# A change to a kernel

A Trainium2 kernel in Tile for eight cores. Each change is traced through the code before it is run; then its result is given, and at the end why.

## The inputs

The reference program's inputs, by name, type and shape, before any split over the cores:

~~~text
L0_attn_x: bfloat16 [8, 512, 128]
L0_ffn_gate_weight: bfloat16 [64, 128]
L0_ffn_e_bias: bfloat16 [64]
L0_ffn_w1: bfloat16 [64, 64, 128]
L0_ffn_w2: bfloat16 [64, 128, 64]
L0_ffn_w3: bfloat16 [64, 64, 128]
L0_ffn_shared_gate: bfloat16 [128, 128]
L0_ffn_shared_up: bfloat16 [128, 128]
L0_ffn_shared_down: bfloat16 [128, 128]
~~~

## The kernel

This version passes the check below.

~~~python
import ml_dtypes
import numpy as np
import concourse.bass as bass
from concourse import mybir
BF = mybir.dt.bfloat16
FP16 = mybir.dt.float16
F32 = mybir.dt.float32
ACT = mybir.ActivationFunctionType
ALU = mybir.AluOpType
AX = mybir.AxisListType
GROUPS = [list(range(8))]
def input_shard_spec():
    a = ("core_a", "core_b", "hbm")
    return {
        "L0_attn_x": (a, None, None),
        "L0_ffn_w1": (a, None, None),
        "L0_ffn_w2": (a, None, None),
        "L0_ffn_w3": (a, None, None),
    }
def kernel(tc, ins, outs):
    nc = tc.nc
    x, gate, ebias = ins["L0_attn_x"], ins["L0_ffn_gate_weight"], ins["L0_ffn_e_bias"]
    w1, w2, w3 = ins["L0_ffn_w1"], ins["L0_ffn_w2"], ins["L0_ffn_w3"]
    sg, su, sd = ins["L0_ffn_shared_gate"], ins["L0_ffn_shared_up"], ins["L0_ffn_shared_down"]
    out = outs[0]
    bf = ml_dtypes.bfloat16
    ident = np.eye(128, dtype=np.float32)
    p = np.arange(128)
    before = (p[:, None] < p[None, :]).astype(np.float32)
    cb_np = np.concatenate([before] * 3 + [before + ident] * 4, axis=1).astype(bf)
    tiny = np.broadcast_to(-(np.arange(64) + 1) * 1e-20, (128, 64)).astype(np.float32)
    hmask = (p[:, None] // 8 == np.arange(16)[None, :]).astype(np.float32)
    ca_np = np.concatenate([ident.astype(bf), hmask.view(bf), hmask.astype(bf)], axis=1)
    cf_np = np.concatenate([tiny, ident], axis=1).astype(np.float32)
    lt_np = -(np.arange(9)[None, :] < np.arange(8)[:, None]).astype(np.float32)
    lt_np[:, 8] = 128.5
    ca_d = nc.inline_tensor(ca_np, name="ca_tab")
    cb_d = nc.inline_tensor(cb_np, name="cb_tab")
    cf_d = nc.inline_tensor(cf_np, name="cf_tab")
    lt_d = nc.inline_tensor(lt_np, name="lt_tab")
    wk_d = [nc.dram_tensor(f"wk_dram{t}", [2, 32, 256], BF) for t in range(2)]
    xh_d = nc.dram_tensor("xh_dram", [16, 512, 8], BF)
    from contextlib import ExitStack
    BANK = 2048
    with ExitStack() as es:
        cp = es.enter_context(tc.sbuf_pool(name="const", bufs=1))
        wp = es.enter_context(tc.sbuf_pool(name="work", bufs=2))
        fb = es.enter_context(tc.sbuf_pool(name="fb", bufs=1))
        pp = es.enter_context(tc.psum_pool(name="pp", bufs=1))
        def ptile(shape, dt, tag, bank, bufs=1):
            return pp.tile(shape, dt, name=tag, tag=tag, offset=bank * BANK, bufs=bufs)
        def rt(shape, dt=F32):
            return ptile(shape, dt, f"rt{flip[0]}", 7 - flip[0])
        flip = [0]
        nmh = cp.tile([128, 1], F32, name="nmh")
        nc.gpsimd.memset(nmh[:], -0.5)
        euler = cp.tile([128, 1], F32, name="euler")
        nc.gpsimd.memset(euler[:], float(np.e))
        zero = cp.tile([128, 512], BF, name="zero")
        nc.vector.memset(zero[:], 0.0)
        def warm(n, width=512):
            pz = ptile([128, 512], F32, "po", 6)
            for _ in range(n):
                nc.tensor.matmul(pz[:, 0:width], zero[:, 0:128], zero[:, 0:width], start=True, stop=True)
        ones = cp.tile([128, 1], BF, name="ones")
        nc.gpsimd.memset(ones[:], 1.0)
        mean_w = cp.tile([128, 1], BF, name="mean_w")
        nc.gpsimd.memset(mean_w[:], 1.0 / 512)
        xm = cp.tile([128, 4, 16, 128], BF, name="xm")
        nc.vector.memset(xm[:, 0, 8:16], 0.0)
        nc.vector.memset(xm[:, 1], 0.0)
        nc.gpsimd.memset(xm[:, 2:4], 0.0)
        warm(5)
        ca = cp.tile([128, 176], BF, name="ca")
        nc.scalar.dma_start(out=ca[:], in_=ca_d[:, :])
        x_sb = cp.tile([128, 4, 128], BF, name="x_sb")
        nc.sync.dma_start(out=x_sb[:], in_=x[0].rearrange("(p k) d -> p k d", k=4))
        cf = cp.tile([128, 192], F32, name="cf")
        nc.sync.dma_start(out=cf[:], in_=cf_d[:, :])
        idb = ca[:, 0:128]
        hmb = ca[:, 160:176]
        hm = ca[:, 128:160].bitcast(F32)
        tiny_t, idf = cf[:, 0:64], cf[:, 64:192]
        graw = cp.tile([64, 128], BF, name="graw")
        nc.sync.dma_start(out=graw[:], in_=gate[:, :])
        w13raw = cp.tile([128, 2, 4, 128], BF, name="w13raw")
        w2raw = cp.tile([128, 8, 64], BF, name="w2raw")
        nc.sync.dma_start(out=w13raw[:, 0], in_=w1.rearrange("e f h -> (e f) h").rearrange("(q p) h -> p q h", p=128))
        nc.sync.dma_start(out=w13raw[:, 1], in_=w3.rearrange("e f h -> (e f) h").rearrange("(q p) h -> p q h", p=128))
        nc.sync.dma_start(out=w2raw[:], in_=w2.rearrange("e h f -> h e f"))
        xT = cp.tile([128, 512], BF, name="xT")
        pts2 = [ptile([128, 256], BF, "tt", 4, 2) for _ in range(2)]
        for k in range(4):
            nc.tensor.transpose(pts2[k // 2][:, (k % 2) * 128 : (k % 2 + 1) * 128], x_sb[:, k], idb)
        pmu = rt([128, 1])
        for k in range(4):
            nc.tensor.matmul(pmu[:], x_sb[:, k], mean_w[:], start=(k == 0), stop=(k == 3))
        nc.vector.tensor_copy(xT[:, 0:256], pts2[0][:])
        nc.scalar.copy(xT[:, 256:512], pts2[1][:])
        wbc = cp.tile([128, 2, 32, 256], BF, name="wbc")
        spare = wbc[:].rearrange("p t j c -> p (t j c)").rearrange("p (a b) -> p a b", b=512)
        xsq = spare[:, 31]
        def mask(eng, s, h):
            eng.tensor_scalar(xm[:, s, h], xT[:, s * 128 : (s + 1) * 128], hm[:, h : h + 1], None, ALU.mult)
        for h in list(range(8, 16)) + list(range(8)):
            s0 = 0 if h >= 8 else 1
            nc.sync.dma_start(
                out=xm[8 * h : 8 * h + 8, s0:4, h],
                in_=xT[8 * h : 8 * h + 8, s0 * 128 : 512].rearrange("p (s t) -> p s t", t=128),
            )
        eb_b = cp.tile([128, 64], BF, name="eb_b")
        nc.sync.dma_start(out=eb_b[:], in_=ebias[:].unsqueeze(0).broadcast_to([128, 64]))
        sraw = cp.tile([128, 3, 128], BF, name="sraw")
        nc.sync.dma_start(out=sraw[:, 0], in_=sg[:, :])
        nc.sync.dma_start(out=sraw[:, 1], in_=su[:, :])
        nc.sync.dma_start(out=sraw[:, 2], in_=sd[:, :])
        cb = cp.tile([128, 896], BF, name="cb")
        nc.sync.dma_start(out=cb[:], in_=cb_d[:, 0:896])
        ust = cb[:, 0:896]
        pid = nc.sync.partition_id()
        lt = cp.tile([64, 9], F32, name="lt")
        nc.sync.dma_start(out=lt[:], in_=lt_d[bass.ds(pid, 1), :].broadcast_to([64, 9]))
        for h in range(2):
            mask(nc.vector, 0, h)
        warm(1)
        musum = cp.tile([128, 1], F32, name="musum")
        muf = cp.tile([128, 16], F32, name="muf")
        mub = cp.tile([128, 2, 16], BF, name="mub")
        nc.scalar.copy(musum[:], pmu[:])
        nc.vector.tensor_scalar(muf[:], hm, musum[:], None, ALU.mult)
        nc.vector.tensor_copy(mub[:, 0], muf[:])
        nc.vector.tensor_tensor(mub[:, 1], muf[:], mub[:, 0], ALU.subtract)
        mu2 = cp.tile([128, 16], BF, name="mu2")
        nc.gpsimd.tensor_tensor(mu2[:], mub[:, 0], mub[:, 0], ALU.mult)
        nc.gpsimd.tensor_tensor(xsq, xT[:], xT[:], ALU.mult)
        for h in range(2, 8):
            mask(nc.vector, 0, h)
        scr = spare[:, 24:30].bitcast(F32).rearrange("p (c a) b -> p c (a b)", a=2)
        sco, prd, slow = scr[:, 0], scr[:, 1], scr[:, 2].rearrange("p (s d) -> p s d", s=4)
        bad = cp.tile([128, 64], BF, name="bad")
        badr = cp.tile([128, 1], BF, name="badr")
        c156 = cp.tile([128, 128], BF, name="c156")
        nc.gpsimd.memset(c156[:], 156.0)
        flag = cp.tile([128, 1], mybir.dt.int32, name="flag")
        nc.gpsimd.memset(slow, 0.0)
        mone = cp.tile([128, 1], F32, name="mone")
        nc.gpsimd.memset(mone[:], -1.0)
        def range_check(pnrm):
            for k in range(4):
                nc.tensor.matmul(pnrm[:, k], xsq[:, k * 128 : (k + 1) * 128], hmb, start=True, stop=False)
                nc.tensor.matmul(pnrm[:, k], c156[:], mu2[:], start=False, stop=True)
            nc.vector.tensor_scalar(bad[:], pnrm[:].rearrange("p k h -> p (k h)"), 75.0, 0.0, ALU.is_gt, ALU.add, accum_out=badr[:])
        def range_flag():
            pf = b7[0][:, 128:129]
            nc.tensor.matmul(pf, c156[:], badr[:], start=True, stop=True)
            nc.vector.tensor_copy(flag[:], pf)
        def slow_attention():
            rv = nc.gpsimd.value_load(flag[0:1, 0:1], min_val=0, max_val=156 * 128 * 64)
            with tc.If(rv > 0):
                g = nc.gpsimd
                kb = spare[:, 0:8].rearrange("p a (b d) -> p (a b) d", d=8)
                kc = spare[:, 8:24].bitcast(F32).rearrange("p (d a) b -> p d (a b)", a=2)
                def tree(v, n, op):
                    while n > 1:
                        n //= 2
                        if op == ALU.add:
                            g.tensor_tensor(v[..., 0:n], v[..., 0:n], v[..., n : 2 * n], ALU.add)
                        else:
                            g.tensor_tensor(v[..., 0:n], v[..., 0:n], v[..., n : 2 * n], ALU.subtract)
                            g.tensor_scalar(v[..., 0:n], v[..., 0:n], 0.0, None, ALU.max)
                            g.tensor_tensor(v[..., 0:n], v[..., 0:n], v[..., n : 2 * n], ALU.add)
                g.dma_start(out=xh_d.rearrange("h (k p) d -> p k h d", p=128)[:, 0], in_=x_sb[:, 0].rearrange("p (h d) -> p h d", d=8))
                for k in range(1, 4):
                    g.dma_start(out=xh_d.rearrange("h (k p) d -> p k h d", p=128)[:, k], in_=x_sb[:, k].rearrange("p (h d) -> p h d", d=8))
                for h in range(16):
                    g.dma_start(out=kb, in_=xh_d[h : h + 1].broadcast_to([128, 512, 8]))
                    km = fb.tile([128, 8], F32, name="km")
                    g.tensor_copy(kc, kb.rearrange("p k d -> p d k"))
                    tree(kc, 512, ALU.add)
                    g.tensor_scalar(km[:], kc[:, :, 0], 1.0 / 512, None, ALU.mult)
                    g.tensor_tensor(kc, kb.rearrange("p k d -> p d k"), km[:].unsqueeze(2).broadcast_to([128, 8, 512]), ALU.subtract)
                    q = fb.tile([128, 8], F32, name="q")
                    o8 = fb.tile([128, 8], F32, name="o8")
                    for s in range(4):
                        g.tensor_tensor(q[:], x_sb[:, s, h * 8 : h * 8 + 8], km[:], ALU.subtract)
                        g.tensor_scalar(sco, kc[:, 0], q[:, 0:1], None, ALU.mult)
                        for d in range(1, 8):
                            g.tensor_scalar(prd, kc[:, d], q[:, d : d + 1], None, ALU.mult)
                            g.tensor_tensor(sco, sco, prd, ALU.add)
                        g.tensor_copy(prd, sco)
                        tree(prd, 512, ALU.max)
                        g.tensor_scalar(sco, sco, prd[:, 0:1], -87.0, ALU.subtract, ALU.max)
                        g.tensor_tensor(sco, euler[:].broadcast_to([128, 512]), sco, ALU.pow)
                        for d in range(8):
                            g.tensor_tensor(prd, sco, kb[:, :, d], ALU.mult)
                            tree(prd, 512, ALU.add)
                            g.tensor_copy(o8[:, d : d + 1], prd[:, 0:1])
                        tree(sco, 512, ALU.add)
                        g.tensor_tensor(sco[:, 0:1], sco[:, 0:1], mone[:], ALU.pow)
                        g.tensor_scalar(slow[:, s, h * 8 : h * 8 + 8], o8[:], sco[:, 0:1], None, ALU.mult)
        V = cp.tile([128, 64, 9], FP16, name="V")
        ck = cp.tile([128, 64], F32, name="ck")
        PE = {mybir.EngineType.PE}
        b6, b7 = [], []
        def prep_values():
            b7.append(rt([128, 512]))
            pkey = b7[0][:, 0:64].rearrange("p (k h) -> p k h", k=4)
            for k in range(4):
                for c in range(2):
                    nc.tensor.matmul(pkey[:, k], xT[:, k * 128 : (k + 1) * 128], mub[:, c], start=(c == 0), stop=(c == 1))
            transposed_w(0)
            nc.scalar.activation(ck[:], pkey[:].rearrange("p k h -> p (k h)"), ACT.Exp, scale=-1.0)
        def transposed_w(m):
            if m == 0:
                b6.append(ptile([128, 2, 512], BF, "rt1", 6))
            for q in range(4):
                nc.tensor.transpose(b6[0][:, m, q * 128 : (q + 1) * 128], w13raw[:, m, q], idb)
            nc.vector.tensor_copy(wmine[:, m], b6[0][:, m])
        def prep_more_values():
            transposed_w(1)
            pnrm = ptile([128, 4, 16], F32, "tt", 4, 2)
            range_check(pnrm)
            nc.vector.tensor_copy(V[:, :, 8], ck[:])
            nc.vector.tensor_tensor(
                V[:, :, 0:8],
                x_sb[:].rearrange("p k (h d) -> p (k h) d", d=8),
                ck[:].unsqueeze(2).broadcast_to([128, 64, 8]),
                ALU.mult,
            )
        wmine = cp.tile([128, 3, 512], BF, name="wmine")
        wall = cp.tile([128, 8, 3, 512], BF, name="wall")
        sT = cp.tile([128, 3, 128], BF, name="sT")
        gT = cp.tile([128, 64], F32, name="gT")
        ebp = cp.tile([128, 64], F32, name="ebp")
        def prep_weights():
            ptw = b7[0][:, 256:512].bitcast(BF)
            for q in range(4):
                src = w2raw[:].rearrange("p e f -> p (e f)")[:, q * 128 : (q + 1) * 128]
                nc.tensor.transpose(ptw[:, q * 128 : (q + 1) * 128], src, idb)
                if q == 1:
                    yield
            yield
            nc.vector.tensor_copy(wmine[:, 2], ptw[:])
            yield
            with tc.collective(replica_groups=GROUPS, shared_outs=[wall[:]], sems=1) as cc:
                (recv,) = cc.sems
                cc.remote_dma_broadcast_einops(
                    wall[:].rearrange("p r m f -> p r (m f)"),
                    wmine[:].rearrange("p m f -> p (m f)"),
                    remote_sem=recv,
                    repeat="R p f -> S p R f",
                )
                yield
                yield from prep_shared()
                cc.wait_inc(recv, 16, acquire=[wall[:]])
            yield
        def prep_shared():
            b6.append(ptile([128, 512], F32, "rt1", 6))
            pts = b6[1][:, 256:512].bitcast(BF)
            for m in range(3):
                nc.tensor.transpose(pts[:, m * 128 : (m + 1) * 128], sraw[:, m], idb)
            nc.tensor.transpose(pts[:, 384:448], graw[:], idb[0:64, 0:64])
            yield
            nc.vector.tensor_copy(gT[:], pts[:, 384:448])
            nc.vector.tensor_scalar(ebp[:], eb_b[:], 0.5, None, ALU.add)
            yield
            nc.vector.tensor_copy(sT[:], pts[:, 0:384].rearrange("p (a b) -> p a b", a=3))
            yield
        x1 = cp.tile([128, 4, 128], F32, name="x1")
        x1T = cp.tile([128, 512], BF, name="x1T")
        Msel = cp.tile([128, 4, 64], BF, name="Msel")
        wTs = cp.tile([64, 512], F32, name="wTs")
        estash = cp.tile([128, 6, 16, 128], BF, name="estash")
        stash_ix = {(1, 0): 0, (2, 0): 1, (3, 0): 2, (2, 1): 3, (3, 1): 4, (3, 2): 5}
        def ln_stats(src):
            st = wp.tile([128, 6], F32, name="st")
            nc.vector.bn_stats(st[:], src)
            return ln_rest(st)
        def ln_rest(st):
            mv = wp.tile([128, 2], F32, name="mv", bufs=3)
            nc.vector.bn_aggr(mv[:], st[:])
            ve = wp.tile([128, 1], F32, name="ve")
            rs = wp.tile([128, 1], F32, name="rs", bufs=3)
            nc.gpsimd.tensor_scalar(ve[:], mv[:, 1:2], 1.0, 1e-5, ALU.mult, ALU.add)
            nc.gpsimd.tensor_tensor(rs[:], ve[:], nmh[:], ALU.pow)
            return mv, rs
        def layernorm(dst, src):
            mv, rs = ln_stats(src)
            nc.vector.tensor_scalar(dst, src, mv[:, 0:1], rs[:], ALU.subtract, ALU.mult)
        units = [(s_, h0, nh) for s_, nh in ((0, 2), (1, 2), (2, 4), (3, 8)) for h0 in range(0, 16, nh)]
        def scores(s, h0, nh):
            nk = 4 - s
            w = nh * 128
            if (s, h0) == (0, 0):
                spans = [(0, 2, ptile([128, 512], F32, "gu0", 0)), (2, 4, ptile([128, 512], F32, "gu1", 1))]
            else:
                spans = [(0, nk, ptile([128, 1024], F32, "S", 0, 2))]
            es_t = wp.tile([128, 1024], BF, name="es_t", bufs=5)
            for j0, j1, ps in spans:
                for jj in range(j0, j1):
                    for c in range(0, w, 512):
                        c1 = min(w, c + 512)
                        nc.tensor.matmul(
                            ps[:, (jj - j0) * w + c : (jj - j0) * w + c1],
                            xT[:, (s + jj) * 128 : (s + jj + 1) * 128],
                            xm[:, s, h0 : h0 + nh].rearrange("p h t -> p (h t)")[:, c:c1],
                            start=True,
                            stop=True,
                        )
                nc.scalar.activation(es_t[:, j0 * w : j1 * w], ps[:, 0 : (j1 - j0) * w], ACT.Exp)
            return es_t
        def keep_transposed(s, h0, nh, es_t):
            nk = 4 - s
            if nk == 1:
                return
            ptt = ptile([128, nk - 1, nh, 128], BF, "tt", 4, 2)
            for jj in range(1, nk):
                for i in range(nh):
                    nc.tensor.transpose(ptt[:, jj - 1, i], es_t[:, (jj * nh + i) * 128 : (jj * nh + i + 1) * 128], idb)
            i0 = stash_ix[(s + 1, s)]
            nc.vector.tensor_copy(estash[:, i0 : i0 + nk - 1, h0 : h0 + nh], ptt[:])
        def pv(s, h0, nh, es_t, po, i0=0, i1=None):
            for i in range(i0, i1 or nh):
                h = h0 + i
                for j in range(4):
                    lhs = (
                        es_t[:, ((j - s) * nh + i) * 128 : ((j - s) * nh + i + 1) * 128]
                        if j >= s
                        else estash[:, stash_ix[(s, j)], h]
                    )
                    nc.tensor.matmul(po[:, h], lhs, V[:, j * 16 + h], start=(j == 0), stop=(j == 3))
        def route(s, po):
            rc = wp.tile([128, 16], F32, name="rc")
            nc.vector.reciprocal(rc[:], po[:, :, 8])
            yield None
            att = wp.tile([128, 128], F32, name="att")
            nc.vector.tensor_tensor(
                att[:].rearrange("p (h d) -> p h d", d=8),
                po[:, :, 0:8],
                rc[:].unsqueeze(2).broadcast_to([128, 16, 8]),
                ALU.mult,
            )
            yield None
            nc.vector.copy_predicated(att[:], flag[:].broadcast_to([128, 128]), slow[:, s])
            yield 0
            ys = wp.tile([128, 128], F32, name="ys", bufs=3)
            nc.vector.tensor_tensor(ys[:], att[:], x_sb[:, s], ALU.add)
            yield None
            st = wp.tile([128, 6], F32, name="st")
            nc.vector.bn_stats(st[:], ys[:])
            yield None
            mv, rs = ln_rest(st)
            yield 1
            nc.vector.tensor_scalar(x1[:, s], ys[:], mv[:, 0:1], rs[:], ALU.subtract, ALU.mult)
            yield 2
            p1 = ptile([128, 128], F32, "gu1", 1) if s == 1 else b6[1][:, 0:128] if s == 0 else rt([128, 128])
            nc.tensor.transpose(p1[:], x1[:, s], idf)
            yield 3
            x1Tf = wp.tile([128, 128], F32, name="x1Tf")
            if s == 1:
                nc.vector.tensor_copy(x1T[:, 128:256], p1[:])
                nc.vector.tensor_copy(x1Tf[:], p1[:])
            else:
                nc.scalar.copy(x1Tf[:], p1[:])
            if s == 0:
                nc.scalar.copy(x1T[:, 0:128], p1[:])
            yield 4
            pl = ptile([128, 64], F32, "gu3", 3) if s == 1 else b6[1][:, 128:192] if s == 0 else rt([128, 64])
            nc.tensor.matmul(pl[:], x1Tf[:], gT[:], start=True, stop=True)
            th = wp.tile([128, 64], F32, name="th", bufs=4)
            nc.scalar.activation(th[:], pl[:], ACT.Tanh, scale=0.5)
            yield 5
            sc = wp.tile([128, 64], F32, name="sc", bufs=4)
            nc.gpsimd.tensor_scalar(sc[:], th[:], 0.5, 0.5, ALU.mult, ALU.add)
            sfc = wp.tile([128, 64], F32, name="sfc", bufs=3)
            nc.vector.scalar_tensor_tensor(sfc[:], th[:], 0.5, ebp[:], ALU.mult, ALU.add)
            yield None
            m8 = wp.tile([128, 8, 8], F32, name="m8")
            for gidx in range(8):
                nc.vector.max(m8[:, gidx], sfc[:, gidx * 8 : (gidx + 1) * 8])
                yield None
            gs = wp.tile([128, 8], F32, name="gs")
            nc.vector.tensor_tensor(gs[:], m8[:, :, 0], m8[:, :, 1], ALU.add)
            yield None
            gm = wp.tile([128, 8], F32, name="gm")
            nc.vector.max(gm[:], gs[:])
            yield 6
            tmp = wp.tile([128, 64], F32, name="tmp", bufs=4)
            nc.vector.scalar_tensor_tensor(
                tmp[:].rearrange("p (a b) -> p a b", b=8),
                gs[:].unsqueeze(2).broadcast_to([128, 8, 8]),
                gm[:, 3:4],
                sfc[:].rearrange("p (a b) -> p a b", b=8),
                ALU.is_ge,
                ALU.mult,
            )
            yield None
            nc.vector.tensor_tensor(tmp[:], tmp[:], tiny_t, ALU.add)
            yield None
            t8 = wp.tile([128, 8], F32, name="t8", bufs=4)
            nc.vector.max(t8[:], tmp[:])
            yield None
            nc.vector.tensor_scalar(Msel[:, s], tmp[:], t8[:, 7:8], None, ALU.is_ge)
            yield 7
            wu = wp.tile([128, 64], F32, name="wu", bufs=4)
            den = wp.tile([128, 1], F32, name="den", bufs=4)
            nc.vector.scalar_tensor_tensor(wu[:], tmp[:], t8[:, 7:8], sc[:], ALU.is_ge, ALU.mult, accum_out=den[:])
            yield None
            nc.vector.tensor_scalar(den[:], den[:], 1e-20, 0.4, ALU.add, ALU.mult)
            yield None
            nc.vector.reciprocal(den[:], den[:])
            yield None
            (nc.gpsimd if s == 0 else nc.vector).tensor_scalar(wu[:], wu[:], den[:], None, ALU.mult)
            yield 8
            if s < 2:
                pwt[s] = rt([64, 2 * s + 1, 128])
            pw = pwt[0][:, 0] if s == 0 else pwt[1][:, s - 1]
            nc.tensor.transpose(pw, wu[:], idf)
            if s >= 2:
                nc.gpsimd.tensor_copy(x1T[:, s * 128 : (s + 1) * 128], x1Tf[:])
            yield 9
            if s < 2:
                nc.scalar.copy(wTs[:, s * 128 : (s + 1) * 128], pw)
            elif s == 3:
                nc.vector.tensor_copy(wTs[:, 256:512], pwt[1][:, 1:3].rearrange("p a b -> p (a b)"))
            yield 10
        def seq(order):
            for b in map(int, order.replace(" ", "")):
                flip[0] = 1 if b in (0, 3) and done[b] < 7 else 0
                got = next(R[b])
                if got is not None:
                    done[b] = got
        done = {}
        pwt = {}
        prs = cp.tile([128, 17, 2, 512], BF, name="prs")
        def wtile(j, m):
            return sT[:, m] if j == 32 else wall[:, j // 4, m, (j % 4) * 128 : (j % 4 + 1) * 128]
        ffn_units = [(q, t) for t in range(2) for q in range(17)]
        gu = {}
        def ffn_mm(k, fill=0):
            q, t = ffn_units[k]
            tok = slice(256 * t, 256 * t + 256)
            n = 2 if q < 16 else 1
            pair = []
            for m in range(2):
                bank = (4 + k % 2 if k < 15 else 4 + (k - 13) % 3 if k < 27 else 4 + (k + 1) % 2) if m == 0 else k % 4 if k < 26 else (k - 26) % 3
                pm = ptile([128, 2, 256], F32, f"gu{bank}", bank)
                for _ in range(fill * m):
                    nc.tensor.matmul(pm[:].rearrange("p a b -> p (a b)"), zero[:, 0:128], zero[:], start=True, stop=True)
                for i in range(n):
                    nc.tensor.matmul(pm[:, i], wtile(2 * q + i, m), x1T[:, tok], start=True, stop=True)
                pair.append(pm)
            gu[k] = pair
        halves = {}
        def ffn_silu(k):
            n = 2 if ffn_units[k][0] < 16 else 1
            sl = wp.tile([128, 2, 256], BF, name="sl", bufs=10)
            nc.scalar.activation(sl[:, 0:n], gu[k][0][:, 0:n], ACT.Silu)
            halves[k] = sl
        def ffn_up(k, kind):
            n = 2 if ffn_units[k][0] < 16 else 1
            pu = gu.pop(k)[1]
            if kind != "D":
                ub = wp.tile([128, 2, 256], BF, name="ub", bufs=8)
                nc.scalar.copy(ub[:, 0:n], pu[:, 0:n])
                pu = ub
            halves[k] = halves[k], pu, kind
        def ffn_act(k, kind):
            ffn_silu(k)
            ffn_up(k, kind)
        def ffn_mul(k):
            q, t = ffn_units[k]
            n = 2 if q < 16 else 1
            sl, pu, kind = halves.pop(k)
            (nc.gpsimd if kind == "P" else nc.vector).tensor_tensor(
                prs[:, q, 0:n, 256 * t : 256 * t + 256], pu[:, 0:n], sl[:, 0:n], ALU.mult
            )
        call = cp.tile([64, 9, 1], F32, name="call")
        nc.gpsimd.memset(call[:, 8], 1.0)
        warm_act = cp.tile([128, 1], F32, name="warm_act")
        pws = prep_weights()
        R = {}
        plan = {
            8: "000", 9: "000", 11: "0", 12: "00", 13: "0", 14: "00000", 15: "00000", 16: "101010", 17: "10101",
            18: "1", 20: "11",
        }
        mixed = {mybir.EngineType.PE, mybir.EngineType.Activation, mybir.EngineType.DVE, mybir.EngineType.Pool}
        with tc.manual_schedule(engines=mixed):
            ets = {0: scores(*units[0])}
            ets[1] = scores(*units[1])
            prep_values()
            po = {}
            for n in range(21):
                if n == 5:
                    slow_attention()
                if n + 2 < len(units):
                    ets[n + 2] = scores(*units[n + 2])
                if n == 0:
                    prep_more_values()
                if n < len(units):
                    keep_transposed(*units[n], ets[n])
                if n < 2:
                    next(pws)
                if n > 0:
                    u = units[n - 1]
                    if u[1] == 0:
                        flip[0] = u[0] % 2
                        po[u[0]] = ptile([128, 16, 9], F32, f"po{flip[0]}", 6 + flip[0])
                    pv(*u, ets.pop(n - 1), po[u[0]])
                    if n == 1:
                        range_flag()
                    for _ in range({2: 1, 9: 1, 12: 2, 15: 1, 20: 1}.get(n, 0)):
                        next(pws)
                    if units[n][0] != u[0]:
                        R[u[0]], done[u[0]] = route(u[0], po[u[0]]), -1
                seq(plan.get(n, ""))
            def cumsum(s):
                nc.tensor.matmul(pc[:], Msel[:, s], ust[:, 384 - 128 * s : 896 - 128 * s], start=(s == 0), stop=(s == 3))
            def mm(*ks):
                for k in ks:
                    ffn_mm(k)
            flip[0] = 1
            po[3] = ptile([128, 16, 9], F32, "po1", 7)
            R[3], done[3] = route(3, po[3]), -1
            A, M = ffn_act, ffn_mul
            nc.scalar.activation(warm_act[:], nmh[:], ACT.Silu)
            et = ets.pop(20)
            pv(*units[20], et, po[3], 0, 4)
            mm(0)
            seq("1")
            pv(*units[20], et, po[3], 4, 8)
            mm(1)
            pv(*units[21], ets.pop(21), po[3])
            seq("20202020 1 2121")
            A(0, "D")
            M(0)
            seq("3131313")
            mm(2)
            A(1, "P")
            M(1)
            seq("2")
            mm(3)
            mm(4)
            seq("2")
            A(2, "P")
            ffn_silu(3)
            seq("2")
            ffn_up(3, "P")
            mm(5)
            seq("2")
            seq("0")
            ffn_silu(4)
            seq("0")
            seq("313 11111 3 1 2")
            seq("3")
            seq("3")
            ffn_up(4, "P")
            mm(6)
            seq("3")
            pc = ptile([64, 512], F32, "po", 6)
            cumsum(0)
            M(2)
            M(3)
            A(5, "P")
            seq("21212222 22 22 3 2323323323 33")
            mm(7)
            cumsum(1)
            A(6, "C")
            M(4)
            seq("31313131 33")
            mm(8)
            cumsum(2)
            A(7, "P")
            mm(9)
            A(8, "P")
            pn = ptile([64, 1], F32, "rt0", 7)
            for s in range(4):
                nc.tensor.matmul(pn[:], Msel[:, s], ones[:], start=(s == 0), stop=(s == 3))
            cmine = cp.tile([64, 1], F32, name="cmine")
            M(6)
            nc.vector.tensor_copy(cmine[:], pn[:])
            M(5)
            with tc.collective(replica_groups=GROUPS, shared_outs=[call[:, 0:8]], sems=1) as cc:
                (recv,) = cc.sems
                cc.remote_dma_broadcast_einops(call[:, 0:8], cmine[:], remote_sem=recv, repeat="R p f -> S p R f")
                M(7)
                seq("23232323")
                mm(10)
                seq("1")
                cumsum(3)
                A(9, "P")
                seq("1")
                mm(11)
                seq("23")
                M(8)
                M(9)
                A(10, "D")
                cc.wait_inc(recv, 16, acquire=[call[:, 0:8]])
            cl = cp.tile([64, 9], F32, name="cl")
            thr = cp.tile([64, 1], F32, name="thr")
            nc.vector.scalar_tensor_tensor(
                cl[:], call[:].rearrange("p r f -> p (r f)"), 1.0, lt[:], ALU.mult, ALU.mult, accum_out=thr[:]
            )
            wk = cp.tile([64, 512], BF, name="wk")
            for t in range(2):
                tok = slice(256 * t, 256 * t + 256)
                if t == 1:
                    M(10)
                    seq("23")
                nc.vector.scalar_tensor_tensor(wk[:, tok], pc[:, tok], thr[:], wTs[:, tok], ALU.is_le, ALU.mult)
                nc.sync.dma_start(out=wk_d[t].rearrange("h j c -> j h c"), in_=wk[:, tok])
            for t in range(2):
                for q0, q1 in ((0, 2), (2, 5), (5, 8), (8, 12), (12, 16)):
                    nc.sync.dma_start(
                        out=wbc[:, t, 2 * q0 : 2 * q1],
                        in_=wk_d[t][:, 2 * q0 : 2 * q1].unsqueeze(1).broadcast_to([2, 64, 2 * (q1 - q0), 256]),
                    )
            fin = cp.tile([128, 4, 128], BF, name="fin")
            every = cp.tile([128, 2, 8, 2, 128], BF, name="every")
            def weigh(q, t, pool):
                tok = slice(256 * t, 256 * t + 256)
                (nc.gpsimd if pool else nc.vector).tensor_tensor(
                    prs[:, q, :, tok], prs[:, q, :, tok], wbc[:, t, 2 * q : 2 * q + 2], ALU.mult
                )
            def open_acc(blocks, bank):
                acc = ptile([128, len(blocks), 128], F32, f"pacc{bank}", bank)
                for n, b in enumerate(blocks):
                    nc.tensor.matmul(acc[:, n], x1T[:, 128 * b : 128 * b + 128], idb, start=(n == 0), stop=False, skip_group_check=True)
                return acc
            def ffn_out(q, t, blocks, acc, last=False):
                for i in range(2 if q < 16 else 1):
                    for n, s in enumerate(blocks):
                        lhs = prs[:, q, i, 256 * t + s * 128 : 256 * t + (s + 1) * 128]
                        nc.tensor.matmul(acc[:, n], lhs, wtile(2 * q + i, 2), start=False, stop=last, skip_group_check=True)
            def finish(acc, blocks):
                k = len(blocks)
                mv2 = wp.tile([128, 2, 2], F32, name="mv2")
                st2 = wp.tile([128, 2, 6], F32, name="st2")
                for i in range(k):
                    nc.vector.bn_stats(st2[:, i], acc[:, i])
                for i in range(k):
                    nc.vector.bn_aggr(mv2[:, i], st2[:, i])
                rs2 = wp.tile([128, 2], F32, name="rs2")
                if k == 1:
                    nc.scalar.activation(rs2[:, 0:1], mv2[:, 0, 1:2], ACT.Sqrt, bias=eps[:])
                else:
                    nc.gpsimd.tensor_scalar(rs2[:], mv2[:, :, 1], 1.0, 1e-5, ALU.mult, ALU.add)
                    nc.gpsimd.tensor_scalar(nb2[:], mv2[:, :, 0], -1.0, None, ALU.mult)
                    nc.gpsimd.tensor_tensor(rs2[:], rs2[:], nmh[:].broadcast_to([128, 2]), ALU.pow)
                    nc.gpsimd.tensor_tensor(nb2[:], nb2[:], rs2[:], ALU.mult)
                return acc, blocks, mv2, rs2
            def normalise(part):
                acc, blocks, mv2, rs2 = part
                if len(blocks) == 1:
                    nc.vector.reciprocal(rs2[:, 0:1], rs2[:, 0:1])
                for i, b in enumerate(blocks):
                    if len(blocks) == 2:
                        nc.scalar.activation(fin[:, b], acc[:, i], ACT.Identity, bias=nb2[:, i : i + 1], scale=rs2[:, i : i + 1])
                        continue
                    nc.vector.tensor_scalar(fin[:, b], acc[:, i], mv2[:, i, 0:1], rs2[:, i : i + 1], ALU.subtract, ALU.mult)
            def send(cc, b0, n, sem):
                cc.remote_dma_broadcast_einops(
                    every[:, b0 // 2, :, b0 % 2 : b0 % 2 + n].rearrange("p r b d -> p r (b d)"),
                    fin[:, b0 : b0 + n].rearrange("p b d -> p (b d)"),
                    remote_sem=sem,
                    repeat="R p f -> S p R f",
                )
            def store(t, eng):
                eng.dma_start(
                    out=out.rearrange("r (p k) d -> p r k d", k=4)[:, :, 2 * t : 2 * t + 2], in_=every[:, t]
                )
            nb2 = cp.tile([128, 2], F32, name="nb2")
            eps = cp.tile([128, 1], F32, name="eps")
            nc.gpsimd.memset(eps[:], 1e-5)
            jobs = [(q, t) for t in range(2) for q in range(16)]
            accs = {}
            made = [0]
            due, ready3 = [], []
            clock = {True: 0.0, False: 0.0}
            left = {0: 16, 2: 16}
            def job(pool):
                if made[0] < 30:
                    q, t = jobs[made[0]]
                    weigh(q, t, pool)
                    clock[pool] = max(clock[pool], clock[False] - 0.4, 0.39 * made[0] + 0.2) + (1.11 if pool else 0.34)
                    made[0] += 1
                    due.append((clock[pool], q, t))
            def outs(upto, most=99, upto3=None):
                due.sort()
                while due and due[0][0] <= upto and most > 0:
                    most -= 1
                    at, q, t = due.pop(0)
                    if t == 0:
                        if 0 not in accs:
                            accs[0] = open_acc((0, 1), 7)
                            ffn_out(16, 0, (0, 1), accs[0])
                        left[0] -= 1
                        ffn_out(q, 0, (0, 1), accs[0], left[0] == 0)
                    else:
                        if 2 not in accs:
                            accs[2] = open_acc((2,), 6)
                            accs[3] = open_acc((3,), 3)
                        left[2] -= 1
                        ffn_out(q, 1, (0,), accs[2])
                        ready3.append((at, q))
                while ready3 and ready3[0][0] <= (upto if upto3 is None else upto3):
                    ffn_out(ready3.pop(0)[1], 1, (1,), accs[3])
            start = 19
            part = None
            wait = 0
            kinds = "PDDDDPD" + "DCDCDCCCCCCCCCCC"
            with ExitStack() as late:
                def advance():
                    nonlocal part, wait, cc
                    if part is not None and wait == 0:
                        normalise(part)
                        cc = late.enter_context(tc.collective(replica_groups=GROUPS, shared_outs=[every[:, 0]], sems=1))
                        send(cc, 0, 2, cc.sems[0])
                        part, wait = None, -1
                    if wait > 0:
                        wait -= 1
                    if part is None and wait == 0 and left[0] == 0:
                        part, wait = finish(accs[0], (0, 1)), 3
                for k in range(11, 34):
                    u = k - start
                    if k + 1 < 34:
                        mm(k + 1)
                    A(k, kinds[k - 11])
                    M(k)
                    if u >= 0:
                        clock[False] += 0.34 if kinds[k - 11] == "C" else 0.6
                        if (u % 3 != 2 or u > 7) and made[0] < 23:
                            job(True)
                        job(False)
                        if u % 3 == 2:
                            job(False)
                        if u > 1:
                            outs(clock[False] - 0.7, 2 if u == 2 or u > 5 else 1)
                    advance()
                while wait >= 0 and left[0] == 0:
                    advance()
                nc.scalar.activation(warm_act[:], eps[:], ACT.Sqrt)
                shared = [True]
                def add_shared():
                    if 2 in accs and shared.pop():
                        ffn_out(16, 1, (0,), accs[2])
                        ffn_out(16, 1, (1,), accs[3])
                    shared.append(False)
                while made[0] < 30:
                    job(False)
                    outs(clock[False] - 0.7)
                    advance()
                    add_shared()
                for n in range(2):
                    for q in (14, 15):
                        tok = slice(256 + 128 * n, 384 + 128 * n)
                        nc.vector.tensor_tensor(
                            prs[:, q, :, tok], prs[:, q, :, tok], wbc[:, 1, 2 * q : 2 * q + 2, 128 * n : 128 * n + 128], ALU.mult
                        )
                add_shared()
                while wait >= 0:
                    outs(1e9, 2, clock[False] - 1)
                    advance()
                outs(1e9, 99, -1)
                for q in (14, 15):
                    ffn_out(q, 1, (0,), accs[2])
                outs(1e9)
                for q in (14, 15):
                    ffn_out(q, 1, (1,), accs[3])
                cc.wait_inc(cc.sems[0], 16, acquire=[every[:, 0]])
            with tc.collective(replica_groups=GROUPS, shared_outs=[every[:, 1]], sems=1) as cc:
                st2 = [wp.tile([128, 6], F32, name=f"st_{b}") for b in (2, 3)]
                mv2 = [wp.tile([128, 2], F32, name=f"mv_{b}") for b in (2, 3)]
                rs2 = [wp.tile([128, 1], F32, name=f"rs_{b}") for b in (2, 3)]
                for i in range(2):
                    nc.vector.bn_stats(st2[i][:], accs[2 + i][:, 0])
                    if i == 0:
                        nc.vector.bn_aggr(mv2[0][:], st2[0][:])
                        nc.scalar.activation(rs2[0][:], mv2[0][:, 1:2], ACT.Sqrt, bias=eps[:])
                nc.vector.reciprocal(rs2[0][:], rs2[0][:])
                nc.vector.bn_aggr(mv2[1][:], st2[1][:])
                nc.scalar.activation(rs2[1][:], mv2[1][:, 1:2], ACT.Sqrt, bias=eps[:])
                for i in range(2):
                    if i == 1:
                        nc.vector.reciprocal(rs2[1][:], rs2[1][:])
                    nc.vector.tensor_scalar(
                        fin[:, 2 + i], accs[2 + i][:, 0], mv2[i][:, 0:1], rs2[i][:], ALU.subtract, ALU.mult
                    )
                    send(cc, 2 + i, 1, cc.sems[0])
                nc.scalar.copy(warm_act[:], fin[:, 3, 0:1])
                store(0, nc.scalar)
                cc.wait_inc(cc.sems[0], 32, acquire=[every[:, 1]])
            store(1, nc.sync)
~~~

## The check

Each version is built for the chip and then run in the instruction-level simulator with its race detector on. The run must end, and the outputs must be finite and agree with the reference within bounds. A version can fail by a data race, a semaphore race, a deadlock, NaN or inf, wrong values, a read of memory that it has not written, or a refusal by the build. The simulator fills memory that was never written with NaN and refuses most reads of bytes that still belong to an earlier tile. Tile gives a tile its slot at its first write; tiles of one tag take their slots in the order in which the code first writes them, while other ready work may be reordered; a deadlock over slots is found when the kernel is built. The race detector takes semaphore waits and drains, with what follows from them, as order. Queue order serves between TensorE's matmuls and transposes, except in the row-tile case below; on another engine it does not order a compute instruction's write after an earlier compute instruction's read, whatever the distance. It also counts as data races, when nothing orders them, two engines on one PSUM bank and 32-partition quadrant, reads included; two matmuls from different row tiles of one tiling mode into one bank and quadrant; and two Pool instructions in which different Q7 cores both read or both write the same 16 partitions, the cores being counted from each operand's start partition. A wait on an engine's compute instruction covers its earlier compute instructions. Most reads of SBUF or PSUM bytes last written under another tensor's name are refused, padding included.

## Change 1, to the kernel above

~~~diff
--- before.py
+++ after.py
@@ -358,8 +358,8 @@
             yield 3
             x1Tf = wp.tile([128, 128], F32, name="x1Tf")
             if s == 1:
+                nc.vector.tensor_copy(x1Tf[:], p1[:])
                 nc.vector.tensor_copy(x1T[:, 128:256], p1[:])
-                nc.vector.tensor_copy(x1Tf[:], p1[:])
             else:
                 nc.scalar.copy(x1Tf[:], p1[:])
             if s == 0:
@@ -481,7 +481,7 @@
         pws = prep_weights()
         R = {}
         plan = {
-            8: "000", 9: "000", 11: "0", 12: "00", 13: "0", 14: "00000", 15: "00000", 16: "101010", 17: "10101",
+            8: "000", 9: "000", 11: "0", 13: "00", 14: "000", 15: "00000", 16: "0010100", 17: "1010101",
             18: "1", 20: "11",
         }
         mixed = {mybir.EngineType.PE, mybir.EngineType.Activation, mybir.EngineType.DVE, mybir.EngineType.Pool}
@@ -526,8 +526,8 @@
             nc.scalar.activation(warm_act[:], nmh[:], ACT.Silu)
             et = ets.pop(20)
             pv(*units[20], et, po[3], 0, 4)
+            seq("1")
             mm(0)
-            seq("1")
             pv(*units[20], et, po[3], 4, 8)
             mm(1)
             pv(*units[21], ets.pop(21), po[3])
@@ -544,24 +544,25 @@
             seq("2")
             A(2, "P")
             ffn_silu(3)
+            ffn_silu(4)
             seq("2")
             ffn_up(3, "P")
             mm(5)
             seq("2")
-            seq("0")
-            ffn_silu(4)
-            seq("0")
+            mm(6)
+            ffn_up(4, "P")
             seq("313 11111 3 1 2")
             seq("3")
             seq("3")
-            ffn_up(4, "P")
-            mm(6)
+            ffn_silu(5)
+            seq("0")
+            seq("0")
             seq("3")
             pc = ptile([64, 512], F32, "po", 6)
             cumsum(0)
             M(2)
             M(3)
-            A(5, "P")
+            ffn_up(5, "P")
             seq("21212222 22 22 3 2323323323 33")
             mm(7)
             cumsum(1)
~~~

### Trace

1. The hunks, in order.
 - `route`, `s == 1`: the two DVE copies out of `p1` ("gu1", bank 1) swap order; they write `x1Tf` and `x1T[:, 128:256]`.
 - `plan`: trips of `R[0]` and `R[1]` move among n = 12, 13, 14, 16 and 17.
 - `seq("1")` goes ahead of `mm(0)`: "gu3" bank 3 against "gu4"/"gu0".
 - `ffn_silu(4)`, `mm(6)`, `ffn_up(4)` and `ffn_silu(5)` move earlier; two `seq("0")` move later; `A(5, "P")` is split. Banks 0, 1, 2, 4, 5 and 7, tags "sl", "ub" and "rt0".

2. The swap. Both copies read one `p1` and write different tiles. The next reader, `nc.tensor.matmul(pl[:], x1Tf[:], gT[:]...)`, comes a yield later, and `mm(0)`, the first reader of `x1T[:, 128:256]`, later still. Order between the copies carries no data.

3. Do the plan counts still match? Old zeros: 3+3+1+2+1+5+5+3+2 = 25. New: 3+3+1+2+3+5+5+3 = 25. Old ones: 3+3+1+2 = 9; new: 2+4+1+2 = 9. `route` has 31 yields; number 25 is `yield 7` (`Msel`). So every later string starts from the same place.

4. Does block 0 meet `b6[1]` in time? `prep_shared` appends it at n = 12, where `next(pws)` runs twice and also writes `gT`. Seven zeros are spent by n = 11. Trip 8 (`p1` in `b6[1][:, 0:128]`) and trip 9 now run at n = 13; trip 10 (`pl`, reading `gT`) at n = 14. The last use of `b6[1]`, the `sT` copy, is at n = 15. `po[2]` ("po0", also bank 6) is first written at n = 17, after all of these. `po[0]`, formerly in bank 6, was read out in trips 1 and 2 at n = 8.

5. Could `pl` with `start=True` harm `pts` before `sT` is copied? The Trainium skill's PSUM page says `first_mm` clears bits, not data, and `pts` accumulates nothing. All are views of one tile, so Tile orders PE, ACT and DVE on that bank. Closed.

6. Block 1 at n = 16 and 17. "0010100" gives zeros 18 to 22 and ones 1 and 2, so `po[1]` in bank 7 is fully read at n = 16. "1010101" gives ones 3 to 6 and zeros 23 to 25. No `rt` tile is made in these trips, so `flip` does not matter. "st", "mv" and "rs" are still first written in block order 0, 1.

7. `seq("1")` is trip 10 of block 1: `x1Tf` came at n = 20, and bank 3 is awaited from the last "S" exponentials, earlier on ACT. `mm(0)` uses banks 4 and 0. Bank 3 is next wanted by `mm(3)`, after the tanh.

8. Banks of the FFN units, k to (gate, up): 3 → (5, 3), 4 → (4, 0), 5 → (5, 1), 6 → (4, 2), 7 → (5, 3). Does `mm(6)` overwrite an unread bank? Bank 4 was read by `ffn_silu(4)`, now placed before it; bank 2 by `A(2, "P")`. `mm(5)` needs bank 5 free: `ffn_silu(3)` precedes it. `mm(7)` needs `ffn_silu(5)` and `ffn_up(3)`, both earlier. Unit 4's up half in bank 0 is copied by `ffn_up(4)`, well before `mm(8)`.

9. Dictionaries: `ffn_silu(5)` reads `gu[5]` after `mm(5)`, and `ffn_up(5)` pops it and fills `halves[5]` before `M(5)`. "sl" is still written in order 3, 4, 5, 6 and "ub" likewise, so the rotations of 10 and 8 are unchanged.

10. Late zeros. Trips 26 to 29 were done in "20202020", so trips 30 and 31 remain. Trip 30 makes `pwt[0]`: `done[0]` is 8, flip 0, "rt0", bank 7. The previous occupant, block 2's `pl`, has its tanh earlier. Block 3's trips 8 and 10 have `done[3] < 7`, so they use "rt1" in bank 6, and finish before `pc` is written there. `nc.scalar.copy(wTs...)` follows in trip 31.

11. Does `pwt[0]` collide with later bank 7 tiles? Ones reach 23 before it, 25 in the next string and 29 in "31313131 33"; `pwt[1]` is made at 30, after `pn`. Thus `pwt[0]`, `pn`, `pwt[1]` come in order, each read before its successor.

12. Can the queues form a cycle? ACT runs silu 3, silu 4, block 2's copy, up 3, tanh, up 4; PE runs trip 8, `mm(5)`, trip 10, `mm(6)`. Every producer precedes its consumer in the written order, and by steps 8, 10 and 11 each bank's old reader precedes its next writer, so no wait points forward.

13. Nothing found fails. The riskiest access is `mm(6)` into bank 4, closed by `ffn_silu(4)` ahead of it; next is `pwt[0]` in bank 7, closed by the tanh before it. The forecast is a pass.

Verdict before the run: it passes the check (chance of passing: 93 in 100).

### Result

The version passed the check.

## Why change 1 passed

A near version read memory that it had not written, or went out of bounds:

~~~text
concourse.bass_interp.WorkerFailure: Worker process crashed during simulation: 1 (exit code 1), 2 (exit code 1), 3 (exit code 1), 4 (exit code 1), 5 (exit code 1), 6 (exit code 1), 7 (exit code 1)
Worker 1 raised RuntimeError: Attempt to read data for sbuf tensor wTs_220 (id: 43) accessed memory that's partially uninitialized
(The other workers' errors are in this exception's `raised`, and on stderr.)
~~~

From that version to this one:

~~~diff
--- before.py
+++ after.py
@@ -359,6 +359,6 @@
             x1Tf = wp.tile([128, 128], F32, name="x1Tf")
             if s == 1:
+                nc.vector.tensor_copy(x1Tf[:], p1[:])
                 nc.vector.tensor_copy(x1T[:, 128:256], p1[:])
-                nc.vector.tensor_copy(x1Tf[:], p1[:])
             else:
                 nc.scalar.copy(x1Tf[:], p1[:])
@@ -482,5 +482,5 @@
         R = {}
         plan = {
-            8: "000", 9: "00", 10: "00", 12: "0", 13: "00", 14: "0000", 15: "00000", 16: "101010", 17: "10101",
+            8: "000", 9: "000", 11: "0", 13: "00", 14: "000", 15: "00000", 16: "0010100", 17: "1010101",
             18: "1", 20: "11",
         }
@@ -527,6 +527,6 @@
             et = ets.pop(20)
             pv(*units[20], et, po[3], 0, 4)
+            seq("1")
             mm(0)
-            seq("1")
             pv(*units[20], et, po[3], 4, 8)
             mm(1)
@@ -545,16 +545,17 @@
             A(2, "P")
             ffn_silu(3)
+            ffn_silu(4)
             seq("2")
             ffn_up(3, "P")
             mm(5)
             seq("2")
-            seq("0")
-            ffn_silu(4)
-            seq("0")
+            mm(6)
+            ffn_up(4, "P")
             seq("313 11111 3 1 2")
             seq("3")
             seq("3")
-            ffn_up(4, "P")
-            mm(6)
+            ffn_silu(5)
+            seq("0")
+            seq("0")
             seq("3")
             pc = ptile([64, 512], F32, "po", 6)
@@ -562,5 +563,5 @@
             M(2)
             M(3)
-            A(5, "P")
+            ffn_up(5, "P")
             seq("21212222 22 22 3 2323323323 33")
             mm(7)
~~~

`route` has 31 yields. The copy `nc.scalar.copy(wTs[:, s * 128 : (s + 1) * 128], pw)` stands between yields 30 and 31, so block 0 must be advanced 31 times before `wk` is formed. Nothing exhausts the generator; only the digits in the strings advance it.

In the passing version the zeros in `plan` are 3+3+1+2+3+5+5+3 = 25. The string "20202020 1 2121" adds four, making 29, and the two `seq("0")` calls add trips 30 and 31. Moving those two calls later keeps them ahead of the `scalar_tensor_tensor` that reads `wTs[:, tok]`.

The near version's `plan` holds 3+2+2+1+2+4+5+3+2 = 24 zeros. With four and two more, block 0 stops at trip 30: `pwt[0]` is transposed, but columns 0 to 127 of `wTs` are never copied. Its message, a partly uninitialized read of `wTs_220`, fits that; the columns follow from the count, as the message does not name them. The deciding rule is the code's own yield count, and the check's refusal of unwritten reads reports the loss.

The moved FFN work holds too: `ffn_silu(4)` reads bank 4 before `mm(6)` rewrites it, and `ffn_silu(5)` precedes `mm(7)` in bank 5.

On a chip. No chip run of this version is shown, and a pass in the simulator leaves that open.

The trace in hindsight. The forecast was right. Step 3 decided it by counting 25 zeros in the old and the new `plan`, and step 10 completed the sum: trips 26 to 29, then 30 and 31 with the `wTs` copy. Recounted, block 0 gets 25+4+2 = 31 trips, the number `route` needs. The pass settles, for the simulator, the reuse of bank 4 by `mm(6)`, the late `pwt[0]` in bank 7 and the queue order of step 12. No step rested on left-out lines.

To carry over. When digits move between the strings that advance a `route` generator, add up each block's digits over `plan` and all later `seq` calls, and check that the sum reaches the trip holding its last write (31 here, for `wTs`) before the reader.
